# A change to a kernel

A Trainium2 kernel in raw Bass. Each change is traced through the code before it is run; then its result is given, and at the end why.

## The inputs

The reference program's inputs, by name, type and shape:

~~~text
L0_attn_x: float32 [8, 256, 256]
L0_attn_Wqkv: float32 [256, 768]
L0_attn_bqkv: float32 [768]
L0_attn_Wout: float32 [256, 256]
L0_attn_bout: float32 [256]
L0_attn_slopes: float32 [16]
L0_ffn_gate_w: float32 [64, 256]
L0_ffn_w_gate: float32 [64, 96, 256]
L0_ffn_w_up: float32 [64, 96, 256]
L0_ffn_w_down: float32 [64, 256, 96]
L1_attn_slope_rate: float32 [16, 1, 1]
L1_attn_w_qkv: float32 [6144, 256]
L1_attn_w_gate: float32 [2048, 256]
L1_attn_w_out: float32 [256, 2048]
L1_attn_norm_w: float32 [2048]
L1_ffn_w_gate: float32 [1024, 256]
L1_ffn_w_up: float32 [1024, 256]
L1_ffn_w_down: float32 [256, 1024]
~~~

## The kernel

This version passes the check below. Parts that the changes do not touch are left out, as marked.

~~~python
from contextlib import ExitStack
import numpy as np
import concourse.bass as bass
from concourse import mybir
F32 = mybir.dt.float32
F32R = mybir.dt.float32r
BF16 = mybir.dt.bfloat16
I32 = mybir.dt.int32
U32 = mybir.dt.uint32
ALU = mybir.AluOpType
ACT = mybir.ActivationFunctionType
AX = mybir.AxisListType.X
P = 128
NB, SEQ, D = 8, 256, 256
T = NB * SEQ
TB = SEQ // P
DC = D // P
H0, HD0 = 16, 16
G0 = 4
NG = H0 // G0
E, TOPK, FE = 64, 8, 96
CAP = 2 * T * TOPK // E
CT = CAP // P
H1, HD1 = 16, 128
C1 = H1 * HD1
FH = 1024
HJ = FH // P
EPS_LN, EPS_RMS = 1e-5, 1e-6
LOWEST = -3.0e38
VG = C1 // 512
HW, FW = DC * 3 * HD1, DC * 2 * P
OUT_SPLIT = H1 - 2
RING = 4
LAYER0_R_WORDS = 2 * DC * SEQ + 2 * DC * 3 * D
HQ = P // (2 * HD0)
ROW_FILLS = 2 * (CAP // 2) // (H1 * SEQ // D)
# ... lines 37 to 39 left out
EXPERT_WORDS = 2 * (DC * 2 * FE + D) + 4 * CT * D + 2 * CAP
EXPERT_R_WORDS = 4 * (DC * 2 * FE + D) + 4 * DC * CAP + 4 * CAP
W1_WORDS = DC * C1 * 4 + H1 * D + 3 * HJ * D
W1_PIECES = E // 2
DROPPED = 65536.0
SENDS = 4
COMBINE_FROM = E - TOPK + 3
CONSTS = {}
# ... lines 48 to 52 left out
NCONST = _at
def shape_constants():
    p = np.arange(P)[:, None]
    i = np.arange(SEQ)[None, :]
    c = np.zeros((P, NCONST), np.float32)
    def put(name, a):
        c[:, CONSTS[name][0]:CONSTS[name][1]] = a
# ... lines 60 to 67 left out
    def __init__(self, eng, sem, per, turn):
        self.eng, self.sem, self.per, self.base, self.n = eng, sem, per, turn * per, 0
    def done(self, ins):
        ins.then_inc(self.sem, 1)
        self.n += 1
    def settled(self, alone=None):
        self.eng.wait_ge(self.sem, self.base + self.n)
        if alone is not None:
            self.eng.sem_inc(alone, 1)
    def end(self):
        assert self.n == self.per, (self.n, self.per)
def build(nc, x, consts, ids, w0, b0qk, b0v, w0out, b0out, slopes0, gatew, moe_in, moe_down,
          slopes1, w1, norm1, identity, out,
          xhat_rows, slot_ids, y_rows):
    with ExitStack() as ctx:
        def sb(name, shape, dt=F32):
            return ctx.enter_context(nc.sbuf_tensor(name, shape, dt))
        def sem(name):
            return ctx.enter_context(nc.semaphore(name))
        bank = [ctx.enter_context(nc.psum_tensor(f"bank{i}", [P, 512], F32)) for i in range(8)]
        X = sb("X", [P, T // P, D])
# ... lines 89 to 95 left out
        SLOT = sb("SLOT", [P, NB, TB * TOPK], I32)
        WGT = sb("WGT", [P, NB, TB * TOPK])
# ... lines 98 to 128 left out
        def stage(*tensors):
            with ExitStack() as own:
                takes = [region(own.enter_context(nc.sbuf_tensor(name, [P, words], dt)))
                         for name, words, dt in tensors]
            return takes if len(takes) > 1 else takes[0]
# ... lines 134 to 136 left out
        WF = take([HJ, FW + D])
        def out_weights(h):
            return W1h[:, h + 2, HW:] if h < OUT_SPLIT else WF[:, h - OUT_SPLIT, FW:]
# ... lines 140 to 144 left out
        PX = [take_s([DC, HQ, 2, SEQ]) for _ in range(2)]
        PJ = [take([HQ, DC, 2, P]) for _ in range(2)]
        cst = take([NCONST])
        def const(name):
            a, b = CONSTS[name]
            return cst[:, a:b]
# ... lines 151 to 154 left out
        GW = take([DC, E])
# ... lines 156 to 176 left out
        eq = take([TB, TOPK, E])
        wsum = take([TB * TOPK])
        scat = [take([TB * TOPK], I32) for _ in range(SENDS)]
        bnA = take([T // P, 6])
        mvA = take([T // P, 2])
        varA = take([T // P])
        rstdA = take([T // P])
        take, take_r = stage(("experts", EXPERT_WORDS, F32), ("experts_r", EXPERT_R_WORDS, F32R))
        WE = DC * 2 * FE
        Wraw = [take([WE + D]) for _ in range(2)]
        Whi, Wlo = ([take_r([WE + D], F32R) for _ in range(2)] for _ in range(2))
        xg = [take([CT, D]) for _ in range(2)]
        xhi, xlo = ([take_r([DC, CAP], F32R) for _ in range(2)] for _ in range(2))
        hB = [take([CAP]) for _ in range(2)]
        hhi, hlo = ([take_r([CAP], F32R) for _ in range(2)] for _ in range(2))
        yo = [take([CT, D]) for _ in range(2)]
        take, take_r = stage(("layer1", LAYER1_WORDS, F32), ("layer1_r", LAYER1_R_WORDS, F32R))
        xh3 = take([TB, D])
        Whi1, Wlo1 = ([take_r([DC * 512], F32R) for _ in range(2)] for _ in range(2))
        x3hi, x3lo, x4hi, x4lo = (take_r([DC, SEQ], F32R) for _ in range(4))
        qkD = [take([2, SEQ]) for _ in range(2)]
        vD = take([TB, C1])
        PD = [take([3, P]) for _ in range(2)]
        sgF = [p.rearrange("p a b -> p (a b)")[:, 0:SEQ] for p in PD]
        gD = [take([SEQ]) for _ in range(2)]
        ghi, glo = ([take_r([SEQ], F32R) for _ in range(2)] for _ in range(2))
        sq = [take([SEQ]) for _ in range(2)]
        ssq = take([SEQ])
        x3 = take([TB, D])
        xh4 = xh3
        NAMES = """
        x_first x_loaded ident_loaded consts_loaded small_loaded w0_loaded w0o_loaded norm_loaded nslope_ready decay0_exp
        decay1_exp decay0_ready decay1_ready bf_ready cleared_v half_ready
        a_w0hi a_w0lo a_xlo a_bqz
        a_xhat a_xT_ps a_xT a_q_ps a_k_ps a_v_ps a_q a_k a_v a_sc_ps a_prob a_pv_ps a_oT
        a_out_ps a_x1 a_xh2 a_x2T_ps a_x2T a_log_ps a_logit a_ln_steps a_var a_rstd a_ln2_steps a_var2 a_rstd2
        a_sel_steps a_ntop a_exp a_selb a_rank_ps a_pos_steps a_slot_steps a_scat zeros_ready low_rows_cleared high_rows_cleared
        b_x_ps b_xhi b_xlo b_whi b_wlo b_dhi b_dlo
        b_gu_ps b_silu b_h b_hhi b_hlo b_y_ps b_ya b_yb
        l1_loaded w1o_scaled dve_carrier pool_carrier
        d_sidx d_wcur d_comb_steps d_ln3_steps d_var3 d_rstd3 d_xh3 d_x3T_ps d_x3T d_x3lo d_x4lo d_whi d_wlo d_v_ps d_v
        d_qk_ps d_qk d_g_ps d_g d_s_ps d_p d_o_ps d_go d_sq d_ssq d_y_ps d_ssq_ps d_var d_rms d_x3
        d_ln4_steps d_var4 d_rstd4 d_xh4 d_x4T_ps d_x4T d_h_ps d_sg d_h d_hhi d_hlo d_down d_ghi d_glo d_out d_stored
        """.split()
        S = {n: sem(n) for n in NAMES}
        b_wgu = [sem(f"b_wgu{i}") for i in range(2)]
        b_wdn = [sem(f"b_wdn{i}") for i in range(2)]
        b_rows = [sem(f"b_rows{i}") for i in range(2)]
        b_stored = [sem(f"b_stored{i}") for i in range(2)]
        a_sent = [sem(f"a_sent{i}") for i in range(SENDS)]
        d_row = [sem(f"d_row{i}") for i in range(TB * TOPK)]
        def row_at(t, k):
            return t * RING + k % RING
        def column(t, k):
            return t * TOPK + TOPK - 1 - k
        V_USE, F_USE, H_USE, USES = 0, VG, VG + HJ, VG + HJ + H1
        def use_number(turn, i):
            if isinstance(turn, int) and turn == 0:
                return i if i < F_USE else i - HJ
            n = turn * USES + (i - HJ)
            return n - VG if isinstance(turn, int) and turn == NB else n
        def uses(front, back):
            return [i for i in range(USES) if (back if F_USE <= i < H_USE else
                                               front or (back and H_USE <= i < H_USE + 2))]
        def two_ahead(turn, i, front, back):
            now = uses(front, back)
            last = isinstance(turn, int) and turn >= LASTB
            line = now + ([] if not front else uses(False, True)[:2] if last else uses(True, True)[:2])
            k = now.index(i) + 2
            if k >= len(line):
                return None
            return (turn if k < len(now) else turn + 1), line[k]
        def raw_weights(i):
            if i < F_USE:
                return W1v[:, i, :]
            if i < H_USE:
                return WF[:, i - F_USE, :] if i >= F_USE + 2 else WF[:, i - F_USE, 0:FW]
            return W1h[:, i - H_USE, :]
        def after(eng, name, value):
            if not isinstance(value, int) or value > 0:
                eng.wait_ge(S[name], value)
        NSMALL = 5
        STATS = ((0, 1), (1, 2), (2, NB))
        B2 = 2
        LASTB = NB - 1
        SENT = 16 * TB * TOPK
        def all_sent(eng):
            for i in range(SENDS):
                eng.wait_ge(a_sent[i], SENT * (NB // SENDS))
        block = ctx.enter_context(nc.Block())
        @block.sync
        def _(sp):
            sp.dma_start(X[:, 0:TB, :], x[:, 0:TB, :]).then_inc(S["x_first"], 16)
            sp.dma_start(ident[:], identity).then_inc(S["ident_loaded"], 16)
            sp.dma_start(cst, consts).then_inc(S["consts_loaded"], 16)
            sp.dma_start(W0, w0).then_inc(S["w0_loaded"], 16)
            sp.dma_start(W0o, w0out).then_inc(S["w0o_loaded"], 16)
            sp.dma_start(GW, gatew).then_inc(S["w0o_loaded"], 16)
            sp.dma_start(nrm[:], norm1).then_inc(S["norm_loaded"], 16)
            sp.wait_ge(S["zeros_ready"], 1)
            n = H1 * SEQ // D
            pieces = y_rows.rearrange("(e h j n) d -> h j e (n d)", h=2, j=ROW_FILLS // 2, n=n)
            for h, done in enumerate(("low_rows_cleared", "high_rows_cleared")):
                for j in range(ROW_FILLS // 2):
                    zeros = D1[E * (j % 2):E * (j % 2 + 1)].rearrange("p a b -> p (a b)")
                    sp.dma_start(pieces[h, j], zeros).then_inc(S[done], 16)
            sp.wait_ge(S["a_pv_ps"], NB * DC)
            def load_expert(e, s):
                after(sp, "b_wlo", e - 1)
                after(sp, "b_dlo", e - 1)
                sp.dma_start(Wraw[s][:, 0:WE], moe_in[bass.ds(e, 1)].rearrange("a p n -> (a p) n")
                             ).then_inc(b_wgu[s], 16)
                sp.dma_start(Wraw[s][0:FE, WE:], moe_down[bass.ds(e, 1)].rearrange("a f d -> (a f) d")
                             ).then_inc(b_wdn[s], 16)
            def store_expert(e, s):
                sp.wait_ge(S["b_ya"], e + 1)
                sp.wait_ge(S["b_yb"], e + 1)
                sp.dma_start(y_rows[bass.ds(e * CAP, CAP), :].rearrange("(p c) d -> p c d", c=CT),
                             yo[s]).then_inc(b_stored[s], 16)
            def expert_step(e, s, more=True):
                if more:
                    load_expert(e + 2, s)
                store_expert(e - 1, 1 - s)
            for s in range(2):
                load_expert(s, s)
            all_sent(sp)
            load_expert(2, 0)
            def load_layer1(i):
                n = W1_WORDS // W1_PIECES
                sp.dma_start(W1[:, bass.ds(i * n, n)], w1[:, bass.ds(i * n, n)]).then_inc(S["l1_loaded"], 16)
            with sp.Fori(0, E // B2 - 2) as i:
                expert_step(i * 2 + 1, 1)
                load_layer1(i)
                expert_step(i * 2 + 2, 0)
            expert_step(E - 3, 1)
            load_layer1(E // B2 - 2)
            expert_step(E - 2, 0, more=False)
            load_layer1(E // B2 - 1)
            expert_step(E - 1, 1, more=False)
            store_expert(E - 1, 1)
            for s in range(2):
                sp.wait_ge(b_stored[s], 16 * E // 2)
            with sp.Fori(0, NB) as b:
                sp.wait_ge(S["d_out"], b + 1)
                sp.dma_start(out[bass.ds(b * SEQ, SEQ), :].rearrange("(t p) d -> p t d", p=P),
                             x3).then_inc(S["d_stored"], 16)
            sp.wait_ge(S["d_stored"], 16 * NB)
        def a_scatter(pool, b, pairs=range(TB * TOPK)):
            if pairs[0] == 0:
                pool.wait_ge(S["a_scat"], b + 1)
                pool.sem_inc(S["pool_carrier"], 1)
            for c in pairs:
                pool.indirect_dma_start(
                    y_rows, bass.IndirectOffsetOnAxis(ap=scat[b % SENDS][:, c:c + 1].bitcast(U32), axis=0),
                    xh2[b % SENDS][:, c // TOPK, :], None, bounds_check=E * CAP - 1, oob_is_err=False,
                ).then_inc(a_sent[b % SENDS], 16)
        def rsqrt(pool, ready, done, v, r, n):
            pool.wait_ge(S[ready], n)
            pool.tensor_tensor(r, v, half[:, 0:v.shape[-1]], ALU.pow).then_inc(S[done], 1)
        @block.gpsimd
        def _(pool):
            pool.memset(one[:], 1.0)
            pool.memset(half[:], -0.5).then_inc(S["half_ready"], 1)
            pool.memset(D1[:], 0.0).then_inc(S["zeros_ready"], 1)
            pool.wait_ge(S["half_ready"], 1)
            for i, (lo, hi) in enumerate(STATS):
                rsqrt(pool, "a_var", "a_rstd", varA[:, lo * TB:hi * TB], rstdA[:, lo * TB:hi * TB], i + 1)
            def turn(b, back, send):
                if send:
                    if b == 2:
                        pool.wait_ge(S["low_rows_cleared"], 16 * (ROW_FILLS // 2))
                    if b == 3:
                        pool.wait_ge(S["high_rows_cleared"], 16 * (ROW_FILLS // 2))
                    a_scatter(pool, b - 2, range(5))
                if back:
                    rsqrt(pool, "a_var2", "a_rstd2", var2[:], rstd2[:], b)
                if send:
                    a_scatter(pool, b - 2, range(5, TB * TOPK))
            for b in range(NB + 1):
                turn(b, b > 0, b > 1)
            a_scatter(pool, LASTB)
            pool.wait_ge(S["a_slot_steps"], NB * SLOT_STEPS)
            all_sent(pool)
            def load_rows(e, s):
                if not isinstance(e, int) or e >= B2:
                    pool.wait_ge(S["b_x_ps"], e - 1)
                    pool.wait_ge(b_rows[s], (e - s) * 8)
                    pool.sem_inc(S["pool_carrier"], 1)
                pool.dma_start(xg[s], y_rows[bass.ds(e * CAP, CAP), :].rearrange("(p c) d -> p c d", c=CT)
                               ).then_inc(b_rows[s], 16)
            for e in range(B2):
                load_rows(e, e)
            with pool.Fori(1, E // B2) as i:
                for s in range(B2):
                    load_rows(i * B2 + s, s)
            def slots_of(b):
                pool.tensor_copy(sidx[:], SLOT[:, b, :] if isinstance(b, int) else
                                 SLOT[:, bass.ds(b, 1), :].rearrange("p a n -> p (a n)")
                                 ).then_inc(S["d_sidx"], 1)
                pool.wait_ge(S["d_sidx"], b + 1)
                pool.sem_inc(S["pool_carrier"], 1)
            def gather_rows(b, k):
                if k >= RING:
                    pool.wait_ge(S["d_comb_steps"], b * COMB_STEPS + TB * (k - RING + 1))
                    pool.sem_inc(S["pool_carrier"], 1)
                for t in range(TB):
                    gather_row(column(t, k), row_at(t, k))
            def gather_row(c, at):
                pool.indirect_dma_start(
                    rows[:, at, :], None, y_rows,
                    bass.IndirectOffsetOnAxis(ap=sidx[:, c:c + 1].bitcast(U32), axis=0),
                    bounds_check=E * CAP - 1, oob_is_err=False).then_inc(d_row[c], 16)
# ... lines 389 to 394 left out
            rsqrt(pool, "d_var3", "d_rstd3", var[:], rstd[:], 1)
            def dturn(b, ahead, back):
                if back:
                    rsqrt(pool, "d_var", "d_rms", var2[:], rstd2[:], b)
                    rsqrt(pool, "d_var4", "d_rstd4", var2[:], rstd2[:], b)
                if ahead:
                    pool.wait_ge(S["d_comb_steps"], (b + 1) * COMB_STEPS)
                    slots_of(b + 1)
                for h in range(H1):
                    if ahead and h < TOPK:
                        gather_rows(b + 1, h)
                    if ahead and h == 11:
                        rsqrt(pool, "d_var3", "d_rstd3", var[:], rstd[:], b + 2)
                    if h > 0:
# ... lines 409 to 419 left out
        def _(pe):
            def transpose4(dst, src):
                for c in range(DC):
                    for t in range(TB):
                        ins = pe.transpose(dst[:, c * SEQ + t * P:c * SEQ + (t + 1) * P],
                                           src[:, t, c * P:(c + 1) * P], ident[:])
                return ins
            def keep_warm(scratch, n):
                for _ in range(n):
                    pe.matmul(scratch[:, 0:P], ident[:], ident[:], start=True, stop=True)
            def a_trans(b):
                pe.wait_ge(S["a_xhat"], b + 1)
                after(pe, "a_pos_steps", (b - 2) * POS_STEPS)
                transpose4(bank[0], xhA).then_inc(S["a_xT_ps"], 1)
            def a_query(b):
                pe.wait_ge(S["a_xlo"], b + 1)
                after(pe, "a_x1", b - 1)
                a_feature_major(0, 2).then_inc(S["a_q_ps"], 1)
            def a_key(b):
                after(pe, "a_k", b)
                a_feature_major(1, 1).then_inc(S["a_k_ps"], 1)
            def a_feature_major(which, bk):
                pe.wait_ge(S["a_w0lo"], which + 1)
                for m in range(DC):
                    cols = slice(which * D + m * P, which * D + (m + 1) * P)
                    for k, (c, W, x_) in enumerate((c, W, x_) for c in range(DC) for W, x_ in (
                            (W0hi, xAhi), (W0hi, xAlo), (W0lo, xAhi))):
                        ins = pe.matmul(bank[bk][:, m * SEQ:(m + 1) * SEQ], W[:, c, cols], x_[:, c, :],
                                        start=(k == 0), stop=(k == 3 * DC - 1))
                return ins
            def a_value(b):
                pe.wait_ge(S["a_q"], b + 1)
                pe.wait_ge(S["a_w0lo"], 3)
                for t in range(TB):
                    o = bank[2][:, t * D:(t + 1) * D]
                    for k, (c, x_, W) in enumerate((c, x_, W) for c in range(DC) for x_, W in (
                            (xAhi, W0hi), (xAhi, W0lo), (xAlo, W0hi))):
                        pe.matmul(o, x_[:, c, t * P:(t + 1) * P], W[:, c, 2 * D:3 * D], start=(k == 0), stop=False)
                    ins = pe.matmul(o, ident[:], bv, start=False, stop=True)
                ins.then_inc(S["a_v_ps"], 1)
            def a_out(b):
                pe.wait_ge(S["a_oT"], b + 1)
                pe.wait_ge(S["a_v"], min(b + 2, NB))
                if b == 0:
                    pe.wait_ge(S["w0o_loaded"], 32)
                    pe.wait_ge(S["x_loaded"], 16)
                for t in range(TB):
                    o = bank[2][:, t * D:(t + 1) * D]
                    for c in range(DC):
                        pe.matmul(o, oTA[:, c, t * P:(t + 1) * P], W0o[:, c, :], start=(c == 0), stop=False)
                    pe.matmul(o, ident[:], bo, start=False, stop=False)
                    ins = pe.matmul(o, ident[:], X[:, b * TB + t, :], start=False, stop=True)
                ins.then_inc(S["a_out_ps"], 1)
            def a_scores(b, n):
                if n == 0:
                    pe.wait_ge(S["a_q"], b + 1)
                    pe.wait_ge(S["a_k"], b + 1)
                q, k_ = qz[b % 2], kf[b % 2]
                for g in range(HQ):
                    r = slice(32 * g, 32 * g + 32)
                    after(pe, "a_prob", (3 * b + n - 1) * HQ + g + 1)
                    if n == 1:
                        for m in range(DC):
                            ins = pe.matmul(bank[3 + g][:, m * 2 * P:(m + 1) * 2 * P], k_[r, m, P:SEQ],
                                            q[r, m, :, P:SEQ], start=True, stop=True)
                    else:
                        m = n // 2
                        ins = pe.matmul(bank[3 + g][:, :], k_[r, m, 0:P], q[r, m, :, :], start=True, stop=True)
                    ins.then_inc(S["a_sc_ps"], 1)
            def a_attend(b, m):
                if m == 0:
                    after(pe, "a_oT", b)
                    pe.wait_ge(S["a_v"], b + 1)
                pe.wait_ge(S["a_prob"], (3 * b + (2 if m == 0 else 3)) * HQ)
                for odd in range(2):
                    for t in range(TB):
                        last = odd == 1 and t == TB - 1
                        for g in range(HQ):
                            h = 8 * m + 2 * g + odd
                            rhs = PX[b % 2][:, m, g, odd, :] if t == 0 else PJ[b % 2][:, g, m, odd, :]
                            ins = pe.matmul(bank[7][32 * g:32 * g + 32, m * SEQ + t * P:(m + 1) * SEQ],
                                            vz[b % 2][:, t, h, :], rhs, start=(odd == 0 and t == 0), stop=last,
                                            skip_group_check=True)
                ins.then_inc(S["a_pv_ps"], 1)
            def a_back2(b):
                pe.wait_ge(S["a_xh2"], b + 1)
                pe.wait_ge(S["a_xlo"], min(b + 3, NB))
                transpose4(bank[0], xh2[b % SENDS]).then_inc(S["a_x2T_ps"], 1)
            def a_logits(b):
                pe.wait_ge(S["a_x2T"], b + 1)
                for t in range(TB):
                    for c in range(DC):
                        ins = pe.matmul(bank[0][:, t * E:(t + 1) * E], x2T[:, c, t * P:(t + 1) * P],
                                        GW[:, c, :], start=(c == 0), stop=(c == DC - 1))
                ins.then_inc(S["a_log_ps"], 1)
            def a_rank(b):
                pe.wait_ge(S["a_selb"], 2 * b + 2)
                for t in range(TB):
                    o = bank[0][:, t * E:(t + 1) * E]
                    pe.matmul(o, before_b[:], sel_b[:, t, :], start=True, stop=False)
                    ins = pe.matmul(o, ones_b[:], seen_b[:, t, :], start=False, stop=True)
                ins.then_inc(S["a_rank_ps"], 1)
            def turn(b, front, ahead, back):
                if ahead:
                    a_trans(b + 1)
                if front:
                    a_scores(b, 0)
                if back:
                    a_out(b - 1)
                if ahead:
                    a_query(b + 1)
                if front:
                    a_scores(b, 1)
                if ahead:
                    a_key(b + 1)
                if front:
                    a_attend(b, 0)
                    a_scores(b, 2)
                if ahead:
                    a_value(b + 1)
                if back:
                    a_back2(b - 1)
                    a_logits(b - 1)
                if front:
                    a_attend(b, 1)
                if back:
                    a_rank(b - 1)
            pe.wait_ge(S["ident_loaded"], 16)
            a_trans(0)
            a_query(0)
            a_key(0)
            pe.wait_ge(S["small_loaded"], 16 * NSMALL)
            a_value(0)
            pe.wait_ge(S["bf_ready"], 2)
            pe.wait_ge(S["cleared_v"], 1)
            for b in range(NB + 1):
                turn(b, b < NB, b + 1 < NB, b > 0)
            pe.wait_ge(S["a_pos_steps"], NB * POS_STEPS)
            def b_trans(e, s):
                pe.wait_ge(b_rows[s], (e - s) * 8 + 16)
                after(pe, "b_xlo", 2 * e)
                for c in range(DC):
                    for t in range(CT):
                        ins = pe.transpose(bank[c][:, t * P:(t + 1) * P], xg[s][:, t, c * P:(c + 1) * P], ident[:])
                ins.then_inc(S["b_x_ps"], 1)
            def b_hidden(e, s):
                pe.wait_ge(S["b_wlo"], e + 1)
                pe.wait_ge(S["b_xlo"], 2 * e + 2)
                after(pe, "b_h", e - 1)
                for w in range(2):
                    n = 0
                    for c in range(DC):
                        at = (c * 2 + w) * FE
                        for W, x_ in ((Whi, xhi), (Whi, xlo), (Wlo, xhi)):
                            ins = pe.matmul(bank[2 + 2 * s + w][0:FE, :], W[s][:, at:at + FE], x_[s][:, c, :],
                                            start=(n == 0), stop=(n == 3 * DC - 1))
                            n += 1
                    ins.then_inc(S["b_gu_ps"], 1)
            def b_out(e, s):
                pe.wait_ge(S["b_hlo"], e + 1)
                pe.wait_ge(S["b_dlo"], e + 1)
                for n in range(2):
                    after(pe, "b_ya" if n == 0 else "b_yb", e)
                    for t in range(2):
                        q = 2 * n + t
                        for k, (h, W) in enumerate(((hhi, Whi), (hhi, Wlo), (hlo, Whi))):
                            ins = pe.matmul(bank[6 + n][:, t * D:(t + 1) * D], h[s][0:FE, q * P:(q + 1) * P],
                                            W[s][0:FE, WE:], start=(k == 0), stop=(k == 2))
                    ins.then_inc(S["b_y_ps"], 1)
            def b_pair(i):
                for s in (1, 0):
                    e = i * 2 + (1 if s else 2)
                    b_trans(e + 1, 1 - s)
                    b_hidden(e, s)
                    b_out(e - 1, 1 - s)
            all_sent(pe)
            keep_warm(bank[6], 22)
            b_trans(0, 0)
            b_trans(1, 1)
            b_hidden(0, 0)
            b_pair(0)
            with pe.Fori(1, E // B2 - 1) as i:
                b_pair(i)
            b_hidden(E - 1, 1)
            b_out(E - 2, 0)
            b_out(E - 1, 1)
            pe.wait_ge(S["b_ya"], E)
            pe.wait_ge(S["b_yb"], E)
            pe.wait_ge(S["l1_loaded"], 16 * W1_PIECES)
            def d_trans3(b):
                pe.wait_ge(S["d_xh3"], b + 1)
                after(pe, "d_x4lo", b - 1)
                after(pe, "d_out", b - 1)
                transpose4(bank[0], xh3).then_inc(S["d_x3T_ps"], 1)
            def d_values(b, tiles):
                for n in tiles:
                    t, g = n % 2, n // 2
                    if n == 0:
                        pe.wait_ge(S["d_x3lo"], b + 1)
                        after(pe, "d_qk", b * H1 - 1)
                    elif n == 1:
                        after(pe, "d_qk", b * H1)
                    elif n == 2:
                        after(pe, "d_p", b * H1)
                    elif n == 4:
                        after(pe, "d_go", b * H1)
                        after(pe, "d_sq", b * H1)
                    elif n >= 6:
                        pe.wait_ge(S["d_v"], b * 8 + n - 5)
                    s = g % 2
                    pe.wait_ge(S["d_whi"], use_number(b, V_USE + g) + 1)
                    for k, (x_, W, c) in enumerate((x_, W, c) for x_, W in (
                            (x3hi, Whi1), (x3lo, Whi1), (x3hi, Wlo1)) for c in range(DC)):
                        if k == 2 * DC:
                            pe.wait_ge(S["d_wlo"], use_number(b, V_USE + g) + 1)
                        ins = pe.matmul(bank[1 + n % 6][:, :], x_[:, c, t * P:(t + 1) * P],
                                        W[s][:, c * 512:(c + 1) * 512], start=(k == 0), stop=(k == 3 * DC - 1))
                    ins.then_inc(S["d_v_ps"], 1)
            def three_passes(outs, use, s, step, hi, lo):
                pe.wait_ge(S["d_whi"], use + 1)
                for n, (out, at) in enumerate(outs):
                    for c in range(DC):
                        for x_ in (hi, lo):
                            pe.matmul(out, Whi1[s][:, c * step + at:c * step + at + P], x_[:, c, :],
                                      start=(n == 0 and c == 0 and x_ is hi), stop=False, skip_group_check=True)
                pe.wait_ge(S["d_wlo"], use + 1)
                for out, at in outs:
                    for c in range(DC):
                        ins = pe.matmul(out, Wlo1[s][:, c * step + at:c * step + at + P], hi[:, c, :],
                                        start=False, stop=(c == DC - 1), skip_group_check=True)
                return ins
            def d_project(b, h):
                after(pe, "d_qk", b * H1 + h - 1)
# ... lines 653 to 661 left out
            def d_scores(b, h):
                pe.wait_ge(S["d_qk"], b * H1 + h + 1)
                after(pe, "d_p", b * H1 + h - 1)
                qk = qkD[h % 2]
                pe.matmul(bank[3 + h % 2][:, 0:SEQ], qk[:, 1, 0:P], qk[:, 0, :], start=True, stop=True)
                pe.matmul(bank[3 + h % 2][:, SEQ:SEQ + P], qk[:, 1, P:SEQ], qk[:, 0, P:SEQ],
                          start=True, stop=True).then_inc(S["d_s_ps"], 1)
            def d_attend(b, h):
                pe.wait_ge(S["d_p"], b * H1 + h + 1)
                pe.wait_ge(S["d_g"], b * H1 + h + 1)
                Ph = PD[h % 2]
                o = bank[5 + h % 2]
                vh = slice(h * HD1, (h + 1) * HD1)
                pe.matmul(o[:, SEQ:2 * SEQ], vD[:, 0, vh], Ph[:, 0:2, :], start=True, stop=False)
                pe.matmul(o[:, SEQ + P:2 * SEQ], vD[:, 1, vh], Ph[:, 2, :], start=False,
                          stop=True).then_inc(S["d_o_ps"], 1)
# ... lines 678 to 695 left out
            def d_square_sums(b):
                pe.wait_ge(S["d_ssq"], (b + 1) * (H1 - 1))
                after(pe, "d_x3lo", b + 2 if not isinstance(b, int) or b < LASTB else NB)
                for t in range(TB):
                    ins = pe.matmul(bank[0][:, t:t + 1], ssq[:, t * P:(t + 1) * P], one[:],
                                    start=True, stop=True)
                ins.then_inc(S["d_ssq_ps"], 1)
            def d_trans4(b):
                pe.wait_ge(S["d_xh4"], b + 1)
                pe.wait_ge(S["d_var"], b + 1)
                transpose4(bank[0], xh4).then_inc(S["d_x4T_ps"], 1)
# ... lines 707 to 749 left out
                    d_down(b - 1, HJ - 2)
                    if not front:
                        d_down(b - 1, HJ - 1)
                if front:
                    for h in range(H1):
                        d_scores(b, h)
                        if h + 1 < H1:
                            d_project(b, h + 1)
                        if back and h == 0:
                            d_down(b - 1, HJ - 1)
                        if h + 1 == H1 - 1 and not (isinstance(b, int) and b == LASTB):
                            d_trans3(b + 1)
                        v_ahead = h == H1 - 1 and not (isinstance(b, int) and b == LASTB)
                        if v_ahead:
                            d_values(b + 1, range(1))
                        d_attend(b, h)
                        if h:
                            d_project_out(b, h - 1)
                        if v_ahead:
                            d_values(b + 1, range(1, 2))
            pe.wait_ge(S["d_comb_steps"], COMB_STEPS)
            keep_warm(bank[7], 15)
            d_trans3(0)
            keep_warm(bank[7], 6)
            d_values(0, range(2))
            dturn(0, True, False)
            dturn(1, True, True)
            with pe.Fori(2, LASTB) as b:
                dturn(b, True, True)
            dturn(LASTB, True, True)
            dturn(NB, False, True)
        @block.scalar
        def _(act):
            act.dma_start(slope[:, 0:H0], slopes0.partition_broadcast(P)).then_inc(S["small_loaded"], 16)
            act.dma_start(slope[:, H0:], slopes1.partition_broadcast(P)).then_inc(S["small_loaded"], 16)
            act.dma_start(bqk, b0qk).then_inc(S["small_loaded"], 16)
            act.dma_start(bv, b0v.partition_broadcast(P)).then_inc(S["small_loaded"], 16)
            act.dma_start(bo, b0out.partition_broadcast(P)).then_inc(S["small_loaded"], 16)
            act.dma_start(X[:, TB:, :], x[:, TB:, :]).then_inc(S["x_loaded"], 16)
            def decay(l, dst, done, heads):
                for h in heads:
                    n = l * H0 + h
                    ins = nc.scalar.activation(dst[:, h, :], dist, ACT.Exp, scale=nslope[:, n:n + 1])
                    if h % 4 == 3:
                        ins.then_inc(S[done], 1)
            act.wait_ge(S["w0_loaded"], 16)
            for i in range(3):
                cols = slice(i * D, (i + 1) * D)
                nc.scalar.activation(W0hi[:, :, cols], W0[:, :, cols], ACT.Copy).then_inc(S["a_w0hi"], 1)
            def copy(dst, src, ready, n, done):
                act.wait_ge(S[ready], n)
                nc.scalar.activation(dst, src, ACT.Copy).then_inc(S[done], 1)
            def split(a, n=DC):
                return a.rearrange("p (a b) -> p a b", a=n)
            def a_xT(b):
                after(act, "a_v_ps", b)
                copy(xAhi, split(bank[0][:, :]), "a_xT_ps", b + 1, "a_xT")
            def a_x1(b):
                copy(X[:, b * TB:(b + 1) * TB, :], split(bank[2][:, :]), "a_out_ps", b + 1, "a_x1")
            def a_query(b):
                act.wait_ge(S["a_q_ps"], b + 1)
                after(act, "a_sc_ps", (b - 1) * 3 * HQ)
                for m in range(DC):
                    for odd in range(2):
                        ins = nc.scalar.activation(qz[b % 2][:, m, odd, :], bank[2][:, m * SEQ:(m + 1) * SEQ],
                                                   ACT.Identity, bias=bqz[:, m, odd:odd + 1],
                                                   scale=parity[:, odd:odd + 1])
                ins.then_inc(S["a_q"], 1)
            def a_keys(b):
                act.wait_ge(S["a_k_ps"], b + 1)
                after(act, "a_sc_ps", (b - 1) * 3 * HQ)
                for m in range(DC):
                    ins = nc.scalar.activation(kf[b % 2][:, m, :], bank[1][:, m * SEQ:(m + 1) * SEQ], ACT.Identity,
                                               bias=bqk[:, 2 + m:3 + m])
                ins.then_inc(S["a_k"], 1)
            def a_vals(b):
                act.wait_ge(S["a_v_ps"], b + 1)
                after(act, "a_pv_ps", (b - 1) * DC)
                for t in range(TB):
                    dst = vz[b % 2][:, t, :, :].rearrange("p a b -> p (a b)")
                    dst = bass.AP(dst.tensor, dst.offset, [dst.ap[0], [4 * HD0, H0 // 2], [3 * HD0, 2], [1, HD0]])
                    ins = nc.scalar.activation(dst, bank[2][:, t * D:(t + 1) * D].rearrange(
                        "p (a b c) -> p a b c", b=2, c=HD0), ACT.Copy)
                ins.then_inc(S["a_v"], 1)
            def a_oT(b):
                after(act, "a_out_ps", b)
                copy(oTA, split(bank[7][:, :]), "a_pv_ps", (b + 1) * DC, "a_oT")
            def a_back2(b):
                after(act, "a_log_ps", b)
                copy(x2T, split(bank[0][:, :]), "a_x2T_ps", b + 1, "a_x2T")
            def a_exp(b):
                act.wait_ge(S["a_ntop"], b + 1)
                after(act, "a_slot_steps", b * SLOT_STEPS)
                for t in range(TB):
                    ins = nc.scalar.activation(prob[:, t, :], logit[:, t, :], ACT.Exp, bias=ntop[:, t:t + 1],
                                               accum_out=psumx[:, t:t + 1])
                ins.then_inc(S["a_exp"], 1)
            def turn(b, front, ahead, back):
                if ahead:
                    a_xT(b + 1)
                if back:
                    a_x1(b - 1)
                if ahead:
                    a_query(b + 1)
                    a_keys(b + 1)
                    a_vals(b + 1)
                if back:
                    a_back2(b - 1)
                    a_exp(b - 1)
                if front:
                    a_oT(b)
            a_xT(0)
            act.wait_ge(S["consts_loaded"], 16)
            act.wait_ge(S["nslope_ready"], 1)
            act.wait_ge(S["a_bqz"], 1)
            a_query(0)
            a_keys(0)
            decay(0, D0, "decay0_exp", range(H0 // 2))
            act.wait_ge(S["cleared_v"], 1)
            a_vals(0)
            decay(0, D0, "decay0_exp", range(H0 // 2, H0))
            for b in range(NB + 1):
                turn(b, b < NB, b + 1 < NB, b > 0)
            act.wait_ge(S["high_rows_cleared"], 16 * (ROW_FILLS // 2))
            decay(1, D1, "decay1_exp", range(H1))
            act.wait_ge(S["a_slot_steps"], NB * SLOT_STEPS)
            def b_copy(e, s):
                after(act, "b_gu_ps", 2 * e - 2)
                act.wait_ge(S["b_x_ps"], e + 1)
                for c in range(DC):
                    nc.scalar.activation(xhi[s][:, c, :], bank[c][:, :], ACT.Copy).then_inc(S["b_xhi"], 1)
            def b_gate_up(e, s):
                act.wait_ge(b_wgu[s], (e - s) * 8 + 16)
                after(act, "b_gu_ps", 2 * e - 2)
                nc.scalar.activation(Whi[s][:, 0:WE], Wraw[s][:, 0:WE], ACT.Copy).then_inc(S["b_whi"], 1)
            def b_down(e, s):
                act.wait_ge(b_wdn[s], (e - s) * 8 + 16)
                after(act, "b_y_ps", 2 * e - 2)
                nc.scalar.activation(Whi[s][0:FE, WE:], Wraw[s][0:FE, WE:], ACT.Copy).then_inc(S["b_dhi"], 1)
            def b_silu(e, s):
                after(act, "b_hlo", e - 1)
                act.wait_ge(S["b_gu_ps"], 2 * e + 1)
                nc.scalar.activation(hB[s][0:FE, :], bank[2 + 2 * s][0:FE, :], ACT.Silu).then_inc(S["b_silu"], 1)
            def b_hidden(e, s):
                after(act, "b_y_ps", 2 * e - 2)
                copy(hhi[s][0:FE, :], hB[s][0:FE, :], "b_h", e + 1, "b_hhi")
            def b_result(e, s):
                if not isinstance(e, int) or e >= 2:
                    act.wait_ge(b_stored[s], (e - s) * 8)
                copy(yo[s][:, 0:2, :], split(bank[6][:, :]), "b_y_ps", 2 * e + 1, "b_ya")
            def b_pair(i):
                for s in (1, 0):
                    e = i * 2 + (1 if s else 2)
                    b_copy(e + 1, 1 - s)
                    b_gate_up(e + 1, 1 - s)
                    b_silu(e, s)
                    b_hidden(e, s)
                    b_result(e - 1, 1 - s)
                    b_down(e + 1, 1 - s)
            for e in range(2):
                b_gate_up(e, e)
                b_down(e, e)
            for e in range(2):
                b_copy(e, e)
            b_silu(0, 0)
            b_hidden(0, 0)
            b_pair(0)
            with act.Fori(1, E // B2 - 1) as i:
                b_pair(i)
            b_silu(E - 1, 1)
            b_hidden(E - 1, 1)
            b_result(E - 2, 0)
            b_result(E - 1, 1)
            for s in range(2):
                act.wait_ge(b_stored[s], 16 * E // 2)
            act.wait_ge(S["b_yb"], E)
            def split_weights(turn, i):
                W = raw_weights(i)
                nc.scalar.activation(Whi1[i % 2][:, 0:W.shape[1]], W, ACT.Copy).then_inc(S["d_whi"], 1)
            def refill(turn, i, front, back):
                if two_ahead(turn, i, front, back):
                    split_weights(*two_ahead(turn, i, front, back))
            def d_high3(b):
                after(act, "d_g_ps", b * H1)
                copy(x3hi, split(bank[0][:, :]), "d_x3T_ps", b + 1, "d_x3T")
            def d_front(b, back, tiles):
                for n in tiles:
                    t, g = n % 2, n // 2
                    if back and n == 6:
                        d_high4(b - 1)
                    act.wait_ge(S["d_v_ps"], b * 8 + n + 1)
                    nc.scalar.activation(vD[:, t, g * 512:(g + 1) * 512], bank[1 + n % 6][:, :],
                                         ACT.Silu).then_inc(S["d_v"], 1)
                    if t == TB - 1:
                        refill(b, V_USE + g, True, back)
            def d_high4(b):
                after(act, "d_h_ps", b * HJ)
                copy(x4hi, split(bank[0][:, :]), "d_x4T_ps", b + 1, "d_x4T")
            def d_back(b, front):
                if not front:
                    d_high4(b)
                for j in range(HJ):
                    act.wait_ge(S["d_h_ps"], b * HJ + j + 1)
                    if j > 1:
                        act.wait_ge(S["d_hlo"], b * HJ + j - 1)
                    nc.scalar.activation(sgF[j % 2], bank[1 + j % 4][:, 0:SEQ], ACT.Silu).then_inc(S["d_sg"], 1)
                    if j > 1:
                        act.wait_ge(S["d_down"], b * HJ + j - 1)
                    refill(b + 1, F_USE + j, front, True)
                    if j == 0:
                        act.wait_ge(S["d_y_ps"], (b + 1) * H1)
                    copy(ghi[j % 2], sgF[j % 2], "d_h", b * HJ + j + 1, "d_hhi")
            def d_refill(b, h, back):
                act.wait_ge(S["d_g_ps"], b * H1 + h + 1)
                if h >= 2:
                    act.wait_ge(S["d_y_ps"], b * H1 + h - 1)
                elif back:
                    act.wait_ge(S["d_down"], b * HJ - 1 + h)
                refill(b, H_USE + h, True, back)
            def d_high_gated(b, h):
                if h == 0:
                    after(act, "d_down", b * HJ)
                copy(ghi[h % 2], gD[h % 2], "d_go", b * H1 + h + 1, "d_ghi")
# ... lines 973 to 1024 left out
        def _(dve):
# ... lines 1026 to 1028 left out
            def decay(dst, ready, done, groups):
                for g in groups:
                    hs = slice(4 * g, 4 * g + 4)
                    dve.wait_ge(S[ready], g + 1)
                    nc.vector.tensor_tensor(dst[:, hs, :], dst[:, hs, :],
                                            causal.unsqueeze(1).broadcast_to([P, 4, SEQ]),
                                            ALU.mult).then_inc(S[done], 1)
# ... lines 1036 to 1045 left out
            def scale_rows(src, dst, mv_, rstd_, turn, rstd_done, free, done):
                for name, n in free:
                    after(dve, name, n)
                dve.wait_ge(S[rstd_done], turn + 1)
                for t in range(TB):
                    ins = nc.vector.tensor_scalar(dst[:, t, :], src(t), mv_[:, t, 0:1], rstd_[:, t:t + 1],
                                                  ALU.subtract, ALU.mult)
                ins.then_inc(S[done], 1)
            def normalize(src, dst, bn_, mv_, var_, rstd_, steps_sem, per, turn, var_done, rstd_done, free, done):
                variances(src, bn_, mv_, var_, steps_sem, per, turn, var_done)
                scale_rows(src, dst, mv_, rstd_, turn, rstd_done, free, done)
            def xtile(b, t):
                return X[:, b * TB + t, :] if isinstance(b, int) else \
                    X[:, bass.ds(b * TB + t, 1), :].rearrange("p a d -> p (a d)")
# ... lines 1060 to 1071 left out
            def a_norm(b):
                after(dve, "a_xT_ps", b)
                dve.wait_ge(S["a_rstd"], min(b + 1, len(STATS)))
                for t in range(TB):
                    n = b * TB + t
                    ins = nc.vector.tensor_scalar(xhA[:, t, :], X[:, n, :], mvA[:, n, 0:1], rstdA[:, n:n + 1],
                                                  ALU.subtract, ALU.mult)
                ins.then_inc(S["a_xhat"], 1)
            def low_part(dst, src, hi):
                return nc.vector.tensor_tensor(dst, src, hi.bitcast(F32), ALU.subtract)
            def a_xlo(b):
                dve.wait_ge(S["a_xT"], b + 1)
                after(dve, "a_v_ps", b)
                low_part(xAlo, bank[0][:, :].rearrange("p (a b) -> p a b", a=DC), xAhi).then_inc(S["a_xlo"], 1)
# ... lines 1086 to 1104 left out
            def a_stats2(b):
                dve.wait_ge(S["a_x1"], b + 1)
                variances(lambda t: xtile(b, t), bn2, mv2, var2, "a_ln2_steps", 4, b, "a_var2")
            def a_norm2(b):
                if b >= SENDS:
                    dve.wait_ge(a_sent[b % SENDS], SENT * (b // SENDS))
                scale_rows(lambda t: xtile(b, t), xh2[b % SENDS], mv2, rstd2, b, "a_rstd2", (), "a_xh2")
# ... lines 1112 to 1169 left out
                def of_batch(tensor):
                    return tensor[:, b, :] if isinstance(b, int) else \
                        tensor[:, bass.ds(b, 1), :].rearrange("p a n -> p (a n)")
# ... lines 1173 to 1179 left out
            def a_slots3(b):
                dve.wait_ge(S["a_slot_steps"], (b + 1) * SLOT_STEPS)
                nc.vector.tensor_copy(scat[b % SENDS], wsum).then_inc(S["a_scat"], 1)
            def turn(b, front, ahead, back):
                if ahead:
                    a_xlo(b + 1)
                if front:
# ... lines 1187 to 1214 left out
            nc.vector.tensor_copy(before_b[:], const("before")).then_inc(S["bf_ready"], 1)
# ... lines 1216 to 1229 left out
            def b_copy(e, s):
                after(dve, "b_gu_ps", 2 * e - 2)
                for c in range(DC):
                    dve.wait_ge(S["b_xhi"], 2 * e + c + 1)
                    nc.vector.tensor_tensor(xlo[s][:, c, :], bank[c][:, :], xhi[s][:, c, :].bitcast(F32),
                                            ALU.subtract).then_inc(S["b_xlo"], 1)
            def b_gate_up(e, s):
                dve.wait_ge(S["b_whi"], e + 1)
                after(dve, "b_gu_ps", 2 * e - 2)
                nc.vector.tensor_tensor(Wlo[s][:, 0:WE], Wraw[s][:, 0:WE], Whi[s][:, 0:WE].bitcast(F32),
                                        ALU.subtract).then_inc(S["b_wlo"], 1)
            def b_down(e, s):
                dve.wait_ge(S["b_dhi"], e + 1)
                after(dve, "b_y_ps", 2 * e - 2)
                nc.vector.tensor_tensor(Wlo[s][0:FE, WE:], Wraw[s][0:FE, WE:], Whi[s][0:FE, WE:].bitcast(F32),
                                        ALU.subtract).then_inc(S["b_dlo"], 1)
            def b_mul(e, s):
                dve.wait_ge(S["b_silu"], e + 1)
                dve.wait_ge(S["b_gu_ps"], 2 * e + 2)
                nc.vector.tensor_tensor(hB[s][0:FE, :], hB[s][0:FE, :], bank[3 + 2 * s][0:FE, :],
                                        ALU.mult).then_inc(S["b_h"], 1)
            def b_rest(e, s):
                dve.wait_ge(S["b_hhi"], e + 1)
                after(dve, "b_y_ps", 2 * e - 2)
                nc.vector.tensor_tensor(hlo[s][0:FE, :], hB[s][0:FE, :], hhi[s][0:FE, :].bitcast(F32),
                                        ALU.subtract).then_inc(S["b_hlo"], 1)
            def b_result(e, s):
                if not isinstance(e, int) or e >= 2:
                    dve.wait_ge(b_stored[s], (e - s) * 8)
                dve.wait_ge(S["b_y_ps"], 2 * e + 2)
                nc.vector.tensor_copy(yo[s][:, 2:4, :], bank[7][:, :].rearrange("p (a b) -> p a b", a=2)
                                      ).then_inc(S["b_yb"], 1)
# ... lines 1262 to 1271 left out
            def d_weights(b):
                after(dve, "d_comb_steps", b * COMB_STEPS)
                nc.vector.tensor_scalar(wcur[:], WGT[:, b, :] if isinstance(b, int) else
                                        WGT[:, bass.ds(b, 1), :].rearrange("p a n -> p (a n)"),
                                        1.0, None, ALU.mult).then_inc(S["d_wcur"], 1)
                dve.wait_ge(S["d_wcur"], b + 1)
# ... lines 1278 to 1311 left out
            def split_weights(turn, i):
                W = raw_weights(i)
                dve.wait_ge(S["d_whi"], use_number(turn, i) + 1)
                low_part(Wlo1[i % 2][:, 0:W.shape[1]], W, Whi1[i % 2][:, 0:W.shape[1]]).then_inc(S["d_wlo"], 1)
            def refill(turn, i, front, back):
                if two_ahead(turn, i, front, back):
                    split_weights(*two_ahead(turn, i, front, back))
            def d_low3(b):
                after(dve, "d_g_ps", b * H1)
                dve.wait_ge(S["d_x3T"], b + 1)
                low_part(x3lo, bank[0][:, :].rearrange("p (a b) -> p a b", a=DC), x3hi).then_inc(S["d_x3lo"], 1)
            def d_low4(b):
                after(dve, "d_h_ps", b * HJ)
                dve.wait_ge(S["d_x4T"], b + 1)
                low_part(x4lo, bank[0][:, :].rearrange("p (a b) -> p a b", a=DC), x4hi).then_inc(S["d_x4lo"], 1)
# ... lines 1327 to 1329 left out
            def d_norm3(b):
                dve.wait_ge(S["d_comb_steps"], (b + 1) * COMB_STEPS)
                dve.sem_inc(S["dve_carrier"], 1)
                normalize(lambda t: xtile(b, t), xh3, bn, mv, var, rstd, "d_ln3_steps", 4, b, "d_var3",
                          "d_rstd3", (("d_x4T_ps", b - 1), ("d_x3T_ps", b)), "d_xh3")
            def d_mask(b, h):
                dve.wait_ge(S["d_s_ps"], b * H1 + h + 1)
                after(dve, "d_o_ps", b * H1 + h - 1)
                s = bank[3 + h % 2]
                nc.vector.tensor_tensor(PD[h % 2][:, 0:2, :].rearrange("p a b -> p (a b)"), s[:, 0:SEQ],
                                        D1[:, h, :], ALU.mult)
                nc.vector.tensor_tensor(PD[h % 2][:, 2, :], s[:, SEQ:SEQ + P], D1[:, h, 0:P],
                                        ALU.mult).then_inc(S["d_p"], 1)
            def d_gate(b, h):
                dve.wait_ge(S["d_sq"], b * H1 + h + 1)
                nc.vector.scalar_tensor_tensor(out=gD[h % 2], in0=gD[h % 2], scalar=1.0,
                                               in1=bank[5 + h % 2][:, SEQ:2 * SEQ], op0=ALU.add,
                                               op1=ALU.mult).then_inc(S["d_go"], 1)
            def d_mean_square(b):
                dve.wait_ge(S["d_ssq_ps"], b + 1)
                nc.vector.tensor_scalar(var2[:], bank[0][:, 0:TB], 1.0 / C1, EPS_RMS, ALU.mult,
                                        ALU.add).then_inc(S["d_var"], 1)
# ... lines 1352 to 1362 left out
            def d_ffn(b, front):
                for j in range(HJ):
                    dve.wait_ge(S["d_sg"], b * HJ + j + 1)
                    nc.vector.tensor_tensor(sgF[j % 2], sgF[j % 2], bank[1 + j % 4][:, SEQ:2 * SEQ],
                                            ALU.mult).then_inc(S["d_h"], 1)
                    refill(b + 1, F_USE + j, front, True)
                    dve.wait_ge(S["d_hhi"], b * HJ + j + 1)
                    low_part(glo[j % 2], sgF[j % 2], ghi[j % 2]).then_inc(S["d_hlo"], 1)
            def d_result(b):
                dve.wait_ge(S["d_down"], (b + 1) * HJ)
                nc.vector.tensor_tensor(x3, bank[0][:, :].rearrange("p (a b) -> p a b", a=TB), x3,
                                        ALU.add).then_inc(S["d_out"], 1)
            def dturn(b, ahead, front, back):
                if back:
                    d_mean_square(b - 1)
# ... lines 1378 to 1392 left out
                if front:
                    for h in range(H1):
# ... lines 1395 to 1399 left out
                        if back and h == 0:
                            d_result(b - 1)
                        if ahead and h == 1:
                            d_weights(b + 1)
                        if ahead and 2 <= h < 2 + TOPK:
                            d_combine(b + 1, h - 2)
                        if ahead and h == 11:
                            d_norm3(b + 1)
                        if ahead and h == H1 - 2:
                            d_low3(b + 1)
                        d_gate(b, h)
# ... lines 1411 to 1425 left out
POS_STEPS = 5
SEL_STEPS = 5
COMB_STEPS = TB * TOPK
def _chunks(a):
    return np.ascontiguousarray(a.reshape(-1, P, a.shape[1]).transpose(1, 0, 2))
def kernel(**inputs):
# ... lines 1432 to 1468 left out
    for name, v in ins.items():
        v = np.ascontiguousarray(v)
        arrays[f"in_{name}"] = v
        args.append(nc.dram_tensor(f"in_{name}", v.shape, mybir.dt.from_np(v.dtype), kind="ExternalInput").ap())
    args.append(nc.dram_tensor("out_0", (T, D), F32, kind="ExternalOutput").ap())
    args.append(nc.dram_tensor("xhat_rows", (T, D), F32, kind="Internal").ap())
    args.append(nc.dram_tensor("slot_ids", (E * CAP, 1), I32, kind="Internal").ap())
    args.append(nc.dram_tensor("y_rows", (E * CAP, D), F32, kind="Internal").ap())
# ... lines 1477 to 1480 left out
~~~

## The check

Each version is built for the chip and then run in the instruction-level simulator with its race detector on. The run must end, and the outputs must be finite and agree with the reference within bounds. A version can fail by a data race, a semaphore race, a deadlock, NaN or inf, wrong values, a read of memory that it has not written, or a refusal by the build. The simulator fills memory that was never written with NaN and refuses most reads of bytes that still belong to an earlier tile.

## Change 1, to the kernel above

~~~diff
--- before.py
+++ after.py
@@ -279,7 +279,7 @@
             for h, done in enumerate(("low_rows_cleared", "high_rows_cleared")):
                 for j in range(ROW_FILLS // 2):
                     zeros = D1[E * (j % 2):E * (j % 2 + 1)].rearrange("p a b -> p (a b)")
-                    sp.dma_start(pieces[h, j], zeros).then_inc(S[done], 16)
+                    sp.dma_start(pieces[0, 0], zeros).then_inc(S[done], 16)
             sp.wait_ge(S["a_pv_ps"], NB * DC)
             def load_expert(e, s):
                 after(sp, "b_wlo", e - 1)
~~~

### Trace

1. The diff has one hunk, in `@block.sync`. The destination of each zero fill changes from `pieces[h, j]` to `pieces[0, 0]`. It touches the DRAM tensor `y_rows`, the source `D1`, and the semaphores `low_rows_cleared` and `high_rows_cleared`, whose increments stay as they were.

2. Sizes. T = 8 * 256 = 2048, and CAP = 2 * 2048 * 8 / 64 = 512. `H1 * SEQ // D` = 16 * 256 / 256 = 16, so n = 16. `ROW_FILLS` = 2 * 256 / 16 = 32, which gives j in 0..15 for each h. `y_rows` has 64 * 512 = 32768 rows of 256 words. The pattern "(e h j n) d -> h j e (n d)" gives pieces of shape [64, 4096], and piece [h, j] covers rows e*512 + h*256 + j*16 up to 15 further rows, for each e.

3. Is the new operand legal? `pieces[0, 0]` is [64, 4096]. `zeros` is D1[0:64] or D1[64:128], flattened to 16 * 256 = 4096 words. The shapes agree exactly as for the other indices, so no refusal comes from this line.

4. Do the counts still work? Each h still issues 16 fills with `.then_inc(S[done], 16)`, so both semaphores end at 256. Pool waits `16 * (ROW_FILLS // 2)` = 256 for each, and ScalarE waits 256 on the high one before `decay(1, D1, ...)`. Every count is reached, which rules out a hang here.

5. Fill order by hand. SP waits `zeros_ready` >= 1, then issues fill (0,0) to rows e*512 + 0..15. It issues fill (0,1) to those same rows, with source D1[64:128], directly afterwards. A middle trip, (0,8), and the last, (1,15), have the same destination. In total 32 DMAs write one set of 1024 rows.

6. Does anything order those writes? The loop body contains no `wait_ge`; the only wait is on `zeros_ready` before it. The Trainium skill's page on DMA bandwidth and descriptors states that two DMAs through the same engine and queue are not ordered in their writes, and that the completion semaphore is the ordering available. No completion is waited for between fill (0,0) and fill (0,1). These are two unordered writes to the same DRAM bytes. All the values are zero, but equal values do not supply an order. The old code had disjoint pieces, so it needed none.

7. Scatters are the next party. In Pool's `turn`, b = 2 waits only `low_rows_cleared` >= 256 and then calls `a_scatter(pool, 0, range(5))`. The high wait comes at b = 3. Before the change, fills with h = 1 wrote rows 256..511 of each expert. Now they write rows 0..15 of each expert. If a batch 0 token takes a slot in those first rows, its scatter has no order against the 16 high fills. A late zero fill could erase a token row. The slot formula in `a_places` and `a_slots1` is partly left out, so the exact rows are not settled; the overlap from step 6 does not need them.

8. What is no longer initialised? Rows 16..511 of every expert have no fill. `y_rows` is an "Internal" tensor, and the other early writer is the scatter, which sends T * TOPK = 16384 rows into 32768 slots. At least half of the slots therefore receive no token, and only 1024 rows are zeroed. So at least 32768 - 16384 - 1024 = 15360 rows stay unwritten when the experts begin.

9. Who reads them? `load_rows(0, 0)` reads `y_rows[bass.ds(e * CAP, CAP), :]`, all 512 rows, into `xg[0]`. It runs after `all_sent(pool)`, and no other printed write precedes it; `store_expert` writes only after the expert has been computed. Unwritten DRAM is therefore certain to be read on every schedule. This is a second certain fault, long after the fills.

10. Does the reuse of D1 suffer? The sources are still read by fills counted in the two semaphores. ScalarE waits the high count before overwriting D1. The low count is covered too: Pool waits it at b = 2, before the later scatters and back work on which the attention phase depends. The sources and their waits are unchanged, so nothing new arises there.

11. Weighing. Two faults stand on every schedule: unordered overlapping writes by the second fill, near the start, and reads of never-written rows at the first expert load. The first is met much earlier. The scatter against the high fills is a further possible race. The forecast is a data race on `y_rows` between fills, with the unwritten read as the alternative should overlapping fills from one queue be let through.

Verdict before the run: it fails with a data race (chance of passing: 2 in 100).

### Result

The version failed with a data race.

~~~text
RaceCondition: Single-core race (core 0)
WRITE(y_rows) without proper synchronization with prior op WRITE(y_rows) that updates low_rows_cleared to 16, but this WRITE only waited on low_rows_cleared >= 0. Both are SDMA packets (numbered per (queue, engine) ring, over the whole run, in the order their producers registered them): prior is packets on HWDGE queue of SP (qSPDynamicHW) engines 0,1,2,3,4,5,6,7,8,9,10,11,12,13,14,15 (#7 on engine 0); current is packets on HWDGE queue of SP (qSPDynamicHW) engines 0,1,2,3,4,5,6,7,8,9,10,11,12,13,14,15 (#8 on engine 0): same ring (engine 0), but no packet from #7 up to (not including) #8 carries [cut]
Prior Instruction I-60 :  SP DMACopy wait:S[zeros_ready]>=1 out=[dt.float32@y_rows_set:[[131072, 64], [1, 4096]]] in=[dt.float32@D1_set:[[4096, 64], [1, 4096]]] queue=qSPDynamicHW mode=Copy oob_is_err=True cce_op=AluOpType.bypass single_packet=False ant_dge_precooked=False  update:S[low_rows_cleared]+=16
Current Instruction I-61 :  SP DMACopy out=[dt.float32@y_rows_set:[[131072, 64], [1, 4096]]] in=[dt.float32@D1_set+262144:[[4096, 64], [1, 4096]]] queue=qSPDynamicHW mode=Copy oob_is_err=True cce_op=AluOpType.bypass single_packet=False ant_dge_precooked=False  update:S[low_rows_cleared]+=16
~~~

## Why change 1 failed

Another version passed the same check. Against the failing version:

~~~diff
--- before.py
+++ after.py
@@ -279,7 +279,7 @@
             for h, done in enumerate(("low_rows_cleared", "high_rows_cleared")):
                 for j in range(ROW_FILLS // 2):
                     zeros = D1[E * (j % 2):E * (j % 2 + 1)].rearrange("p a b -> p (a b)")
-                    sp.dma_start(pieces[0, 0], zeros).then_inc(S[done], 16)
+                    sp.dma_start(pieces[h, j], zeros).then_inc(S[done], 16)
             sp.wait_ge(S["a_pv_ps"], NB * DC)
             def load_expert(e, s):
                 after(sp, "b_wlo", e - 1)
@@ -533,17 +533,17 @@
                 if ahead:
                     a_key(b + 1)
                 if front:
+                    a_scores(b, 2)
                     a_attend(b, 0)
-                    a_scores(b, 2)
+                if back:
+                    a_back2(b - 1)
+                    a_logits(b - 1)
+                if front:
+                    a_attend(b, 1)
+                if back:
+                    a_rank(b - 1)
                 if ahead:
                     a_value(b + 1)
-                if back:
-                    a_back2(b - 1)
-                    a_logits(b - 1)
-                if front:
-                    a_attend(b, 1)
-                if back:
-                    a_rank(b - 1)
             pe.wait_ge(S["ident_loaded"], 16)
             a_trans(0)
             a_query(0)
@@ -852,12 +852,13 @@
                 if ahead:
                     a_query(b + 1)
                     a_keys(b + 1)
-                    a_vals(b + 1)
                 if back:
                     a_back2(b - 1)
                     a_exp(b - 1)
                 if front:
                     a_oT(b)
+                if ahead:
+                    a_vals(b + 1)
             a_xT(0)
             act.wait_ge(S["consts_loaded"], 16)
             act.wait_ge(S["nslope_ready"], 1)
~~~

The cause is `sp.dma_start(pieces[0, 0], zeros)`, which no longer varies with `h` and `j`. All 32 fills write the same 64 * 16 = 1024 rows of `y_rows`. I-60 is the first fill, from `D1_set`. I-61 is the second, from `D1_set+262144` (64 * 4096), with the identical destination `[[131072, 64], [1, 4096]]`. The loop holds no wait, so I-61 waited only on `low_rows_cleared >= 0`, while I-60's completion raises it to 16.

The deciding rule is on the Trainium skill's DMA page: two DMAs through one engine and queue are not ordered in their writes, and the completion semaphore is the ordering. The message applies the same rule.

Hunk 1 restores `pieces[h, j]`. The destinations become disjoint, 2 * 16 * 1024 = 32768 rows, so no order among fills is needed. That cures the fault, and it also restores the missing fills.

On a chip the reported pair writes zeros over zeros, so that pair does no harm by value. The same line also lets the high fills land on rows that batch 0 scatters may use after only the low wait, and it leaves most rows uncleared. Whether either reaches the output depends on the left-out slot code, and was not run.

The trace in hindsight. The forecast was right, and by the reported cause. Step 6 decided it: no wait between fills (0,0) and (0,1), which are I-60 and I-61. The recount holds: 32 fills, 1024 rows, and at least 15360 rows unwritten. Steps 9 and 11 go too far in placing the unwritten read at the first expert load: the bound of 15360 rows is over all 64 experts, so some expert's load must read unwritten rows, but it does not show that expert 0's load does. The result settles the doubt left in step 11, whether overlapping fills on one queue would be let through: they are refused. The scatter race of step 7 rested on left-out slot lines and stays open. The unwritten read of steps 8 and 9 was not reached. The passing version has neither, since `pieces[h, j]` covers all 32768 rows and the high fills stay out of the low half.

To carry over. When a DMA destination inside a loop loses its loop index, check whether successive DMAs now write the same bytes with no completion wait between them, even if the values are equal, and count which rows are no longer initialised.
